# A change to a kernel

A Trainium2 kernel in raw Bass. Each change is traced through the code before it is run; then its result is given, and at the end why.

## The inputs

From the reference program:

~~~python
kernel_name = 'mk_xattn_ffn_d1_seqx_r4_0907f7'
~~~

The reference program's inputs, by name, type and shape:

~~~text
x: float32 [16, 112, 1024]
ctx_4096: float32 [16, 375, 1024]
L0_xattn_Wq: float32 [1024, 1024]
L0_xattn_Wk: float32 [1024, 256]
L0_xattn_Wv: float32 [1024, 256]
L0_xattn_Wo: float32 [1024, 1024]
L0_ffn_w1: float32 [3584, 1024]
L0_ffn_w1_scale: float32 [28, 8]
L0_ffn_w3: float32 [3584, 1024]
L0_ffn_w3_scale: float32 [28, 8]
L0_ffn_w2: float32 [1024, 3584]
L0_ffn_w2_scale: float32 [8, 28]
~~~

## The kernel

This version passes the check below. Parts that the changes do not touch are left out, as marked.

~~~python
def build_program(nc, x, ctx, wq, wk, wv, wo, w1, w1_scale, w3, w3_scale, w2, w2_scale, out):
    import concourse.bass as bass
    from concourse import mybir
    from contextlib import ExitStack
    f32, f32r = mybir.dt.float32, mybir.dt.float32r
    ALU, AX, ACT = mybir.AluOpType, mybir.AxisListType, mybir.ActivationFunctionType
    P = 128
    B, SQ, D = x.shape
    SK = ctx.shape[1]
    KV = wk.shape[1]
    HD = 32
    NKV = KV // HD
    J = D // KV
    NH = NKV * J
    R = P // HD
    NG = NKV // R
# ... lines 17 to 20 left out
    CK = 125
    NC = SK // CK
# ... lines 23 to 25 left out
    HALF = TOK // 2
    TB = HALF // 2
    NT_TOK = TOK // P
    NP = NI // 2
    KH = KT // 2
# ... lines 31 to 34 left out
    FB = 512
# ... lines 36 to 47 left out
    def sem(name):
        return top.enter_context(nc.semaphore(name))
    def split_product(pe, acc, lhs, rhs, first, last, onto=False):
# ... lines 51 to 56 left out
    def wait(eng, s, value):
        if not isinstance(value, int) or value > 0:
            eng.wait_ge(s, value)
    with top:
        ident = top.enter_context(nc.sbuf_tensor("ident", [P, P], f32))
        neghalf = top.enter_context(nc.sbuf_tensor("neghalf", [P, 1], f32))
        bank = [top.enter_context(nc.psum_tensor(f"bank{i}", [P, FB], f32)) for i in range(8)]
        hold = top.enter_context(nc.sbuf_tensor("hold", [1, 3], f32))
        consts = sem("consts")
        stash = top.enter_context(nc.sbuf_tensor("stash", [P, 12, D], f32))
# ... lines 67 to 73 left out
        S = stash[:, 6:8, :].rearrange("p a (c b n) -> p (a c) b n", c=2, n=P)
# ... lines 75 to 101 left out
        def load_tile(sp, t):
            slot = t % 2
# ... lines 104 to 129 left out
        def queries():
            with ExitStack() as st:
                def sb(name, shape, dt=f32):
                    return st.enter_context(nc.sbuf_tensor("q_" + name, shape, dt))
# ... lines 134 to 141 left out
                w_hi, w_lo = sem("q_w_hi"), sem("q_w_lo")
# ... lines 143 to 161 left out
                with nc.Block() as block:
# ... lines 163 to 219 left out
                    def _(dve):
                        def statistics(t):
                            slot = t % 2
# ... lines 223 to 231 left out
                            nc.vector.tensor_scalar(veps[:, slot:slot + 1], aggr[:, slot, 1:2],
                                                    EPS, None, ALU.add).then_inc(veps_done, 1)
# ... lines 234 to 238 left out
                        def split_w(g, k):
                            dve.wait_ge(w_hi, KT * g + k + 1)
                            to_lo(wcols(w_l, k, g), perm(wraw, g)[:, k], wcols(w_h, k, g)
                                  ).then_inc(w_lo, 1)
                        def split_x(grp, n):
                            dve.wait_ge(xT_hi, 2 * GB * grp + n + 1)
                            to_lo(xT_part(xT_l, grp, n),
                                  bank[n % 2][:, 0:4 * SQ].rearrange("p (k q) -> p k q", k=4),
                                  xT_part(xT_h, grp, n)).then_inc(xT_lo, 1)
# ... lines 248 to 278 left out
                    def _(act):
                        def split_w(g, k):
                            if g == 0:
                                act.wait_ge(w_loaded[k], 16)
                            else:
                                act.wait_ge(w_loaded[KT], 16 * KT)
                            nc.scalar.activation(wcols(w_h, k, g), perm(wraw, g)[:, k], ACT.Copy
                                                 ).then_inc(w_hi, 1)
                        def split_x(grp, n):
                            if n == 0:
                                wait(act, p_done, C * (grp - 1))
                            act.wait_ge(t_done, 2 * GB * grp + n + 1)
                            nc.scalar.activation(
                                xT_part(xT_h, grp, n),
                                bank[n % 2][:, 0:4 * SQ].rearrange("p (k q) -> p k q", k=4),
                                ACT.Copy).then_inc(xT_hi, 1)
# ... lines 295 to 311 left out
                    def _(pe):
                        def transposes(grp, n):
# ... lines 314 to 316 left out
                            for k in range(4):
                                kk = 4 * kh + k
                                last = pe.transpose(bank[n % 2][:, k * SQ:(k + 1) * SQ],
                                                    xn[:, s, kk * P:(kk + 1) * P],
                                                    ident[0:SQ, 0:SQ])
                            last.then_inc(t_done, 1)
# ... lines 323 to 325 left out
                        for grp in range(NGRP):
                            pe.wait_ge(xT_lo, 2 * GB * (grp + 1))
                            for c in range(C):
                                wait(pe, p_lo, C * grp + c - 1)
                                for k in range(KT):
                                    if grp == 0 and c % J == 0:
                                        pe.wait_ge(w_lo, KT * (c // J) + k + 1)
                                    last = split_product(
# ... lines 334 to 339 left out
                                last.then_inc(p_done, 1)
        def attention():
            with ExitStack() as st:
                def sb(name, shape, dt=f32):
                    return st.enter_context(nc.sbuf_tensor("a_" + name, shape, dt))
# ... lines 345 to 351 left out
                pr, prsum = sb("pr", [P, R, NC, J * SQ]), sb("prsum", [CK, R, J * SQ])
                o, l = sb("o", [P, NG, J * SQ]), sb("l", [P, NG, J * SQ])
                nm = sb("nm", [SQ, 2, NH])
                nm_h, nm_l = sb("nm_h", [NH, SQ], f32r), sb("nm_l", [NH, SQ], f32r)
                ones = sb("ones", [CK, HD])
                s_bank, st_bank, pj_bank = bank[0:2], bank[2:4], bank[4:6]
                o_bank, l_bank = bank[6], bank[7]
                w_hi, w_lo = sem("a_w_hi"), sem("a_w_lo")
# ... lines 360 to 362 left out
                v_done, v_out, v_moved = sem("a_v_done"), sem("a_v_out"), sem("a_v_moved")
# ... lines 364 to 368 left out
                st_done, exp_done, pv_done = sem("a_st_done"), sem("a_exp_done"), sem("a_pv_done")
                two_added, all_added = sem("a_two_added"), sem("a_all_added")
                sums_done, l_copied = sem("a_sums_done"), sem("a_l_copied")
                o_copied, l_inverted, o_scaled = sem("a_o_copied"), sem("a_l_inv"), sem("a_o_scaled")
                NT = 2 * NC
                NU = NG * NC * R
                STEPS, U0 = 32, 6
# ... lines 376 to 384 left out
                        at += 1
                    KV_OUT[at] = m
                HEADS, h0 = [], 0
                for s in range(STEPS):
                    n = 0 if s >= STEPS - 2 else 2 if s in (18, 24) else 1
# ... lines 390 to 396 stand in the diff
                def first(b):
                    return isinstance(b, int) and b == -3
                def kv_bank(par, m):
                    return pj_bank[(m + par) % 2]
                def t_bank(par, n):
# ... lines 402 to 404 left out
                def accumulated(eng, pb, m):
                    if m < NG:
                        eng.wait_ge(k_lo, NG * pb + m + 1)
                    else:
                        wait(eng, v_out, NC * pb + m - NG + 1)
                def cT_part(cT, par, n):
                    c, kh = n // 2, n % 2
                    return cT[:, 1 - par, 4 * kh:4 * kh + 4, c * CK:(c + 1) * CK]
# ... lines 413 to 427 left out
                with nc.Block() as block:
                    @block.sync
                    def _(sp):
# ... lines 431 to 435 left out
                        def body(i, par, trans, proj, score, attn):
# ... lines 437 to 449 left out
                            if isinstance(b, int) and b == B - 2:
                                sp.wait_ge(t_done, NT * B)
                                sp.wait_ge(v_moved, B)
# ... lines 453 to 467 left out
                        def load_stacks(i, par, b, g):
                            pb = b + 2
                            wait(sp, st_done, NU * b + NC * R * (g + 1))
# ... lines 471 to 481 left out
                        sp.wait_ge(pv_done, NC * NG * (B - 1))
# ... lines 483 to 486 left out
                    def _(pool):
# ... lines 488 to 494 left out
                        def add(b, g, last):
                            n = NG * b + g
                            pool.wait_ge(exp_done, R * (NC * n + 2 + last))
                            if last:
                                pool.wait_ge(two_added, n + 1)
                                pool.tensor_tensor(prsum[:], prsum[:], pr[0:CK, :, 2, :], ALU.add
                                                   ).then_inc(all_added, 1)
                            else:
                                wait(pool, sums_done, n)
                                pool.tensor_tensor(prsum[:], pr[0:CK, :, 0, :], pr[0:CK, :, 1, :],
                                                   ALU.add).then_inc(two_added, 1)
                        def scale(b, g):
                            n = NG * b + g
                            pool.wait_ge(o_copied, n + 1)
                            pool.wait_ge(l_inverted, J * (n + 1))
# ... lines 510 to 587 left out
                    def _(act):
                        act.wait_ge(wkv_loaded, 32)
                        def copy_out(b, g):
                            act.wait_ge(pv_done, NC * (NG * b + g + 1))
                            wait(act, o_stored[g], 16 * b)
                            nc.scalar.activation(o[:, g, :], o_bank[:, 0:J * SQ], ACT.Copy
                                                 ).then_inc(o_copied, 1)
# ... lines 595 to 599 left out
                        def body(i, par, trans, proj, score, attn):
                            b = 2 * i + par
                            pb, tb = b + 2, b + 3
                            for s in range(STEPS):
# ... lines 604 to 610 left out
                                if trans and s in T_STEP:
                                    n = T_STEP[s]
                                    act.wait_ge(t_done, NT * tb + n + 1)
                                    if n == 0:
                                        wait(act, v_done, NC * pb)
# ... lines 616 to 628 left out
                                if attn and 0 <= s - U0 < NU:
                                    u = s - U0
                                    g, c, r = u // (NC * R), u // R % NC, u % R
                                    act.wait_ge(st_done, NU * b + u + 1)
# ... lines 633 to 635 left out
                                    if r == 0:
                                        wait(act, pv_done, NC * (NG * b + g - 1) + c + 1)
                                        if c != 1:
                                            wait(act, all_added if c == 2 else two_added, NG * b + g)
                                    nc.scalar.activation(pr[0:CK, r, c, :],
                                                         st_bank[u % 2][0:CK, 0:J * SQ], ACT.Exp,
                                                         scale=SCALE).then_inc(exp_done, 1)
# ... lines 643 to 648 left out
                    def _(pe):
                        def sums(b, g):
                            pe.wait_ge(all_added, NG * b + g + 1)
                            wait(pe, l_copied, NG * b + g)
                            for r in range(R):
                                last = pe.matmul(l_bank[r * HD:(r + 1) * HD, 0:J * SQ], ones[:, :],
                                                 prsum[:, r, :], start=True, stop=True)
                            last.then_inc(sums_done, 1)
                        def body(i, par, trans, proj, score, attn):
                            b = 2 * i + par
                            sb_, pb, tb = b + 1, b + 2, b + 3
                            for s in range(STEPS):
# ... lines 661 to 670 left out
                                if attn and s == 0:
                                    pe.wait_ge(max_done, NH * (b + 1))
                                    done = NC * (b + 2)
                                    pe.wait_ge(v_out, min(done, NC * B) if isinstance(done, int)
                                               else done)
                                    pe.transpose(nm_bank(par)[0:NH, 0:SQ], nm[:, par, :],
                                                 ident[0:SQ, 0:SQ]).then_inc(nmT_done, 1)
                                if trans and s in T_STEP:
                                    n = T_STEP[s]
                                    c, kh = n // 2, n % 2
                                    if n == 0:
                                        pe.wait_ge(c_loaded[1 - par], 16 * NC * (i + 2 + par))
# ... lines 683 to 690 left out
                                    for k in range(4):
                                        kk = 4 * kh + k
                                        last = pe.transpose(t_bank(par, n)[:, k * CK:(k + 1) * CK],
                                                            ctx_in[:, 1 - par, c, kk * P:(kk + 1) * P],
                                                            ident[0:CK, 0:CK])
                                    last.then_inc(t_done, 1)
                                if proj and s in KV_AT:
                                    m, ks = KV_AT[s]
                                    if m == 0 and ks[0] == 0:
                                        if isinstance(b, int) and b == -2:
                                            pe.wait_ge(w_lo, KT)
                                            pe.wait_ge(ready, 4)
                                        pe.wait_ge(t_lo, NT * (pb + 1))
                                    elif ks[0] == 0:
                                        if trans:
                                            pe.wait_ge(t_lo, NT * tb + m)
                                        elif m == 1:
# ... lines 708 to 710 left out
                                    for k in ks:
                                        if m < NG:
                                            part = slice(m * P, (m + 1) * P)
                                            last = split_product(
# ... lines 715 to 718 left out
                                        else:
                                            keys = slice((m - NG) * CK, (m - NG + 1) * CK)
                                            last = split_product(
                                                pe, kv_bank(par, m)[0:CK, 0:KV],
# ... lines 723 to 725 left out
                                    if ks[-1] == KT - 1:
                                        last.then_inc(k_done if m < NG else v_done, 1)
                                if attn and 0 <= s - U0 < NU:
                                    u = s - U0
                                    g, c, r = u // (NC * R), u // R % NC, u % R
                                    if u == 0:
                                        pe.wait_ge(nm_loaded[par], 32 * (i + 1))
                                    wait(pe, exp_done, NU * b + u - 1)
                                    pe.matmul(st_bank[u % 2][0:CK, 0:J * SQ],
                                              kst[0:98, par, g * R + r, c * CK:(c + 1) * CK],
                                              qst[0:98, par, g * R + r, :], start=True, stop=True
                                              ).then_inc(st_done, 1)
                                if attn and s in SUMS:
                                    g, back = SUMS[s]
# ... lines 740 to 757 stand in the diff
            with ExitStack() as st:
                C = NG * J
                def sb(name, shape, dt=f32):
                    return st.enter_context(nc.sbuf_tensor(f"m_{name}", shape, dt))
                def s_(name):
# ... lines 763 to 769 left out
                w_hi, w_lo = s_("w_hi"), s_("w_lo")
# ... lines 771 to 775 left out
                o_bank, t_bank = bank[0:2], bank[2:4]
                with nc.Block() as block:
                    @block.sync
                    def _(sp):
# ... lines 780 to 782 left out
                        sp.wait_ge(w_lo, C)
# ... lines 784 to 810 left out
                    def _(act):
# ... lines 812 to 827 left out
                        act.wait_ge(wo_loaded, 16 * R * C)
# ... lines 829 to 840 left out
                    def _(dve):
# ... lines 842 to 845 left out
                        def residual_norm(t):
                            slot = t % 2
                            dve.wait_ge(x_loaded[slot], 16 * (t // 2 + 1))
                            wait(dve, res_stored[slot], 16 * (t // 2))
# ... lines 850 to 873 left out
                        for c in range(C):
                            dve.wait_ge(w_hi, c + 1)
                            to_lo(w_l[:, c, :], wo_raw[:, c, :], w_h[:, c, :]).then_inc(w_lo, 1)
# ... lines 877 to 885 left out
                    def _(pe):
# ... lines 887 to 891 left out
                        def products(t):
                            pe.wait_ge(a_lo, t + 1)
                            for n in range(2):
                                pe.wait_ge(y_done, 2 * t + n - 1)
                                for c in range(C):
                                    last = product(t % 2, n, c)
                                last.then_inc(o_done, 1)
                        def transposes(t):
                            pe.wait_ge(xn_done, t + 1)
                            for kh in range(2):
                                wait(pe, t_out, 2 * t + kh - 1)
                                for k in range(KH):
                                    last = pe.transpose(t_bank[kh][:, k * P:(k + 1) * P],
                                                        xn[:, t % 2, KH * kh + k, :], ident[:])
                                last.then_inc(t_done, 1)
                        pe.wait_ge(a_lo, 1)
                        for c in range(C):
                            pe.wait_ge(w_lo, c + 1)
                            for n in range(2):
                                last = product(0, n, c)
                                if c == C - 1:
                                    last.then_inc(o_done, 1)
# ... lines 914 to 917 left out
        def gate_up(xT):
            with ExitStack() as st:
                def sb(name, shape, dt=f32):
                    return st.enter_context(nc.sbuf_tensor("g_" + name, shape, dt))
                def s_(name):
                    return sem("g_" + name)
                XH, XL = sb("XH", [P, 7, KH, TB], f32r), sb("XL", [P, 7, KH, TB], f32r)
                WH, WL = sb("WH", [P, 7, KH, P], f32r), sb("WL", [P, 7, KH, P], f32r)
                su, Sh = sb("su", [P, 3, TB]), sb("Sh", [P, 4, TB])
                t1 = sb("t1", [P, KH, TB])
                raw_scaled, wT_made = s_("raw_scaled"), s_("wT_made")
                wT_stored = [s_("wT_stored0"), s_("wT_stored1")]
                wT_loaded = [s_("wT_loaded0"), s_("wT_loaded1")]
                x_loaded_, S_made, T_made = s_("x_loaded"), s_("S_made"), s_("T_made")
                w_hi, w_lo, x_hi, x_lo = s_("w_hi"), s_("w_lo"), s_("x_hi"), s_("x_lo")
                prod, first_out, summed = s_("prod"), s_("first_out"), s_("summed")
                silu_done, h_done, Sh_made = s_("silu"), s_("h_done"), s_("Sh_made")
# ... lines 935 to 943 stand in the diff
                T2 = xflat[:, 2 * D:4 * D].rearrange("p (i n) -> p i n", i=4)
# ... lines 945 to 952 stand in the diff
                    flat = hb[:, 1, :, :].rearrange("p a n -> p (a n)") if g == 0 else (
# ... lines 954 to 961 stand in the diff
                    else:
                        eng.wait_ge(wT_loaded[mi % 2], 16 * ((mi - NM) // 2 + 1))
                def hcols(g):
                    return slice(g * TB, (g + 1) * TB)
                with nc.Block() as block:
                    @block.sync
                    def _(sp):
# ... lines 969 to 971 left out
                        def load_wT(mi):
                            if mi >= NM + 2:
                                sp.wait_ge(w_lo, 7 * (mi - 1))
                                sp.wait_ge(S_made, 4 * (mi - 1))
                            else:
                                sp.wait_ge(w_lo, 7 * (mi - 1))
                                sp.wait_ge(S_made, 4 * (mi - 1))
                                for stored in wT_stored:
                                    sp.wait_ge(stored, 16 * NP)
                            sp.dma_start(wT[:, mi % 2], wt_scr[mi - NM]
                                         ).then_inc(wT_loaded[mi % 2], 16)
                        def store_h(P_):
                            g, p = P_ // NP, P_ % NP
                            sp.wait_ge(h_done, 4 * P_ + 4)
                            for i, b in ((0, H11), (2, H21), (5, H22)):
                                sp.dma_start(h_scr[i, :, p, hcols(g)], hb[:, P_ % 2, b, 0:TB]
                                             ).then_inc(h_stored[P_ % 2], 16)
                            for k, i in enumerate((4, 1, 3, 6)):
                                sp.wait_ge(Sh_made, 4 * P_ + k + 1)
                                sp.dma_start(h_scr[i, :, p, hcols(g)], Sh[:, k, :]
                                             ).then_inc(sh_stored, 16)
                        def load_raw2(p):
                            if p:
                                sp.wait_ge(w2T_made, 4 * p)
                            else:
                                sp.wait_ge(x_lo, 7 + 2)
                            cols = w2.rearrange("(c i) (p q n) -> p q i c n", i=BL, p=NP, q=Q4)
                            for q in range(Q4):
                                sp.dma_start(raw2[q * BL:(q + 1) * BL, :, :], cols[p, q]
                                             ).then_inc(raw2_loaded, 16)
                        def store_w2(p):
                            sp.wait_ge(w2T_made, 4 * p + 4)
                            for i, r, n in ((0, 0, 0), (2, 1, 0), (6, 1, 1)):
                                sp.dma_start(b_scr[i, :, p, :], w2T[:, r, n * FB:(n + 1) * FB]
# ... lines 1006 to 1013 left out
                        load_raw(sp, 2)
                        store_wT(1)
                        for mi in range(2 * NM):
                            if mi == 2:
                                sp.wait_ge(x_lo, 7)
# ... lines 1019 to 1036 stand in the diff
                    def _(pool):
                        def sums(mi):
                            r = [quarter(mi, a, b) for a in range(2) for b in range(2)]
# ... lines 1040 to 1051 stand in the diff
                            pool.tensor_tensor(s4, a12, s2, ALU.subtract).then_inc(S_made, 1)
                        def hidden_sums(P_):
                            h = hb[:, P_ % 2, :, 0:TB]
                            pool.wait_ge(h_done, 4 * P_ + 4)
                            wait(pool, sh_stored, 64 * P_)
                            pool.tensor_tensor(Sh[:, 0, :], h[:, H12, :], h[:, H22, :], ALU.add
                                               ).then_inc(Sh_made, 1)
                            pool.wait_ge(Sh_made, 4 * P_ + 1)
                            pool.tensor_tensor(Sh[:, 1, :], Sh[:, 0, :], h[:, H11, :], ALU.subtract
                                               ).then_inc(Sh_made, 1)
                            pool.tensor_tensor(Sh[:, 2, :], h[:, H11, :], h[:, H12, :], ALU.subtract
                                               ).then_inc(Sh_made, 1)
                            pool.wait_ge(Sh_made, 4 * P_ + 2)
                            pool.tensor_tensor(Sh[:, 3, :], h[:, H21, :], Sh[:, 1, :], ALU.subtract
                                               ).then_inc(Sh_made, 1)
                        def x_sums(g, last):
                            b11, b12, b21, b22 = (block_of(s, t) for s in range(2) for t in range(2))
                            if not last:
                                pool.wait_ge(x_loaded_, 16)
                                pool.tensor_tensor(t1[:, :, :], b12, b11, ALU.subtract
                                                   ).then_inc(T_made, 1)
                                pool.wait_ge(T_made, 4 * g + 1)
                                pool.wait_ge(wT_made, 4 * NM)
                                pool.tensor_tensor(t2(g), b22, t1[:, :, :], ALU.subtract
                                                   ).then_inc(T_made, 1)
# ... lines 1077 to 1083 stand in the diff
                            wait(pool, b_stored, 112 * p)
                            b11, b12, b21, b22 = (w2T[:, r, n * FB:(n + 1) * FB]
                                                  for r in range(2) for n in range(2))
                            pool.tensor_tensor(T2[:, 0, :], b12, b11, ALU.subtract
                                               ).then_inc(T2_made, 1)
                            pool.wait_ge(T2_made, 4 * p + 1)
# ... lines 1090 to 1098 left out
                        for mi in range(2 * NM):
                            if mi >= 2 and mi % 2 == 0:
                                hidden_sums(mi // 2 - 1)
                            if mi == NM - 2:
                                x_sums(1, False)
                            if mi == NM - 1:
                                x_sums(1, True)
                            if mi + 2 < 2 * NM:
                                sums(mi + 2)
                            if mi > NM and mi % 2 == 1:
                                down_sums((mi - NM) // 2)
                        hidden_sums(2 * NP - 1)
                    @block.scalar
                    def _(act):
# ... lines 1113 to 1120 left out
                                                         ).then_inc(raw_scaled, 1)
                        def scale_raw2(p):
                            act.wait_ge(raw2_loaded, 64 * (p + 1))
                            for d in range(KT):
                                part = raw2[:, 4 * d:4 * d + 4, :]
                                nc.scalar.activation(part, part, ACT.Copy,
# ... lines 1127 to 1142 stand in the diff
                            nc.scalar.activation(XH[:, i, :, :], x_source(g, i), ACT.Copy
                                                 ).then_inc(x_hi, 1)
                        def first_copy(mi):
# ... lines 1146 to 1154 stand in the diff
                            nc.scalar.activation(hb[:, P_ % 2, b, 0:TB], src, ACT.Silu
                                                 ).then_inc(silu_done, 1)
                        act.wait_ge(sc_placed, 3 * Q4)
                        scale_raw(0)
                        for i in range(3):
                            split_x(0, i)
                            split_w(0, i)
                        scale_raw(1)
                        for i in range(3, 7):
                            split_x(0, i)
                            split_w(0, i)
                        for mi in range(2 * NM):
                            P_, nxt = mi // 2, mi + 1 < 2 * NM
                            for i in range(7):
                                act.wait_ge(prod, 7 * mi + i + 1)
# ... lines 1170 to 1176 stand in the diff
                                        gate(P_, H11, A_[0][:, 0:TB])
                                if mi == NM - 1:
                                    split_x(1, i)
                                if nxt:
                                    split_w(mi + 1, i)
                                if mi % 2 == 0:
# ... lines 1183 to 1190 stand in the diff
                    @block.vector
                    def _(dve):
                        def make_wT(mi, n):
                            r, s = n // 2, n % 2
                            if n == 0:
                                dve.wait_ge(raw_scaled, 4 * mi + 4)
                                if mi >= 2:
                                    dve.wait_ge(wT_stored[mi % 2], 16 * (mi // 2))
                                    dve.wait_ge(w_hi, 7 * (mi - 1))
                                    dve.wait_ge(S_made, 4 * (mi - 1))
                            src = raw[:, :, :].rearrange("p (q r) (s b j) -> p r s b q j",
                                                         r=2, s=2, j=BL)[:, r, s]
                            dst = quarter(mi, r, s).rearrange("p b (q j) -> p b q j", j=BL)
                            nc.vector.transpose(dst, src).then_inc(wT_made, 1)
                        def make_w2T(p, n):
                            r, s = n // 2, n % 2
                            if n == 0:
                                dve.wait_ge(raw2_scaled, KT * (p + 1))
                                dve.wait_ge(x_lo, 14)
# ... lines 1210 to 1215 left out
                        def split_w(mi, i):
                            dve.wait_ge(w_hi, 7 * mi + i + 1)
                            to_lo(WL[:, i, :, :], w_source(mi, i), WH[:, i, :, :]).then_inc(w_lo, 1)
                        def split_x(g, i):
                            dve.wait_ge(x_hi, 7 * g + i + 1)
                            to_lo(XL[:, i, :, :], x_source(g, i), XH[:, i, :, :]).then_inc(x_lo, 1)
                        def x_sums(n):
                            b11, b12, b21, b22 = (block_of(s, t) for s in range(2) for t in range(2))
                            out, left, right = ((t1[:, :, :], b12, b11), (t2(0), b22, t1[:, :, :]),
                                                (b12, b22, b12), (b21, b21, t2(0)))[n]
                            if n == 1:
# ... lines 1227 to 1237 stand in the diff
                            dve.wait_ge(silu_done, 4 * P_ + n)
                            nc.vector.tensor_tensor(hb[:, P_ % 2, b, 0:TB], src,
                                                    hb[:, P_ % 2, b, 0:TB], ALU.mult
                                                    ).then_inc(h_done, 1)
                        for n in range(4):
                            make_wT(0, n)
                        x_sums(0)
# ... lines 1245 to 1258 stand in the diff
                            P_, up, nxt = mi // 2, mi % 2 == 1, mi + 1 < 2 * NM
                            for i in range(7):
                                dve.wait_ge(prod, 7 * mi + i + 1)
                                if i == 1:
                                    if up:
# ... lines 1264 to 1292 stand in the diff
                    def _(pe):
                        for mi in range(2 * NM):
                            g, P_, m = mi // NM, mi // 2, mi % 2
                            for i in range(7):
                                pe.wait_ge(w_lo, 7 * mi + i + 1)
                                if mi % NM == 0:
                                    pe.wait_ge(x_lo, 7 * g + i + 1)
                                if i == 0 and P_:
# ... lines 1301 to 1314 stand in the diff
                                    last = split_product(
                                        pe, OUT[i][m][:, 0:TB],
                                        (WH[:, i, k, :], WL[:, i, k, :]),
                                        (XH[:, i, k, :], XL[:, i, k, :]),
                                        FIRST[i] and k == 0, k == KH - 1, not FIRST[i])
                                last.then_inc(prod, 1)
        def down():
            with ExitStack() as st:
                def sb(name, shape, dt=f32):
                    return st.enter_context(nc.sbuf_tensor("d_" + name, shape, dt))
# ... lines 1325 to 1343 left out
                def rows(r, t):
                    out_rows, m = [], t * P
                    while m < (t + 1) * P:
                        n = min((t + 1) * P, (m // TB + 1) * TB) - m
                        out_rows.append((m - t * P, n, m // TB * HALF + r * TB + m % TB))
# ... lines 1349 to 1353 left out
                with nc.Block() as block:
# ... lines 1355 to 1435 left out
                    def _(dve):
# ... lines 1437 to 1445 left out
                        def out_tile(n):
# ... lines 1447 to 1458 left out
                            elif i == 1:
                                nc.vector.tensor_tensor(v, acc, v, ALU.add).then_inc(v_done, 1)
                                dve.wait_ge(v_done, n + 1)
                                into(0, 1, v).then_inc(c_done, 1)
                            elif i == 3:
                                nc.vector.tensor_tensor(v, acc, v, ALU.add).then_inc(v_done, 1)
# ... lines 1465 to 1474 left out
                    def _(pe):
                        for n in range(N):
# ... lines 1477 to 1484 left out
                            for p in range(NP):
# ... lines 1486 to 1488 left out
                                last = split_product(
# ... lines 1490 to 1520 left out
~~~

## The check

Each version is built for the chip and then run in the instruction-level simulator with its race detector on. The run must end, and the outputs must be finite and agree with the reference within bounds. A version can fail by a data race, a semaphore race, a deadlock, NaN or inf, wrong values, a read of memory that it has not written, or a refusal by the build. The simulator fills memory that was never written with NaN and refuses most reads of bytes that still belong to an earlier tile. The race detector takes semaphore waits and drains, with what follows from them, as order. Queue order serves between TensorE's matmuls and transposes, except in the row-tile case below; on another engine it does not order a compute instruction's write after an earlier compute instruction's read, whatever the distance. It also counts as data races, when nothing orders them, two engines on one PSUM bank and 32-partition quadrant, reads included; two matmuls from different row tiles of one tiling mode into one bank and quadrant; and two Pool instructions in which different Q7 cores both read or both write the same 16 partitions, the cores being counted from each operand's start partition. A wait on an engine's compute instruction covers its earlier compute instructions. Most reads of SBUF or PSUM bytes last written under another tensor's name are refused, padding included.

## Change 1, to the kernel above

~~~diff
--- before.py
+++ after.py
@@ -390,7 +390,7 @@
                     HEADS.append(range(h0, h0 + n))
                     h0 += n
                 assert h0 == NH
-                PV = {U0 + R * (NC * g + c + 1) + 1: (g, c) for g in range(NG) for c in range(NC)}
+                PV = {U0 + R * NC * (g + 1) + 1: g for g in range(NG)}
                 SUMS = {2: (1, 1), 22: (0, 0)}
                 INV = {25: (0, 0), 27: (0, 1), 28: (0, 2), 31: (0, 3),
                        5: (1, 0), 8: (1, 1), 11: (1, 2), 14: (1, 3)}
@@ -740,18 +740,18 @@
                                     if not (isinstance(b, int) and b < back):
                                         sums(b - back, g)
                                 if attn and s in PV:
-                                    g, c = PV[s]
-                                    if c == 0:
-                                        wait(pe, o_copied, NG * b + g)
-                                        pe.wait_ge(v_moved, b + 1)
-                                    pe.wait_ge(exp_done, NU * b + R * (NC * g + c + 1))
-                                    for r in range(R):
-                                        h = (g * R + r) * HD
-                                        last = pe.matmul(
-                                            o_bank[r * HD:(r + 1) * HD, 0:J * SQ],
-                                            v[:, par, c, h:h + HD], pr[0:CK, r, c, :],
-                                            start=c == 0, stop=c == NC - 1)
-                                    last.then_inc(pv_done, 1)
+                                    g = PV[s]
+                                    wait(pe, o_copied, NG * b + g)
+                                    pe.wait_ge(v_moved, b + 1)
+                                    for c in range(NC):
+                                        pe.wait_ge(exp_done, NU * b + R * (NC * g + c + 1))
+                                        for r in range(R):
+                                            h = (g * R + r) * HD
+                                            last = pe.matmul(
+                                                o_bank[r * HD:(r + 1) * HD, 0:J * SQ],
+                                                v[:, par, c, h:h + HD], pr[0:CK, r, c, :],
+                                                start=c == 0, stop=c == NC - 1)
+                                        last.then_inc(pv_done, 1)
                         each(pe, body)
                         sums(B - 1, 1)
         def mixing(xT):
@@ -935,9 +935,9 @@
                 raw2_loaded, raw2_scaled = s_("raw2_loaded"), s_("raw2_scaled")
                 w2T_made, T2_made = s_("w2T_made"), s_("T2_made")
                 NM = 2 * NP
-                A_, B_, C_ = [bank[0], bank[3]], [bank[1], bank[4]], [bank[2], bank[5]]
-                OUT = [A_, B_, A_, B_, C_, B_, C_]
-                FIRST = [True, True, False, False, True, False, False]
+                A_, B_, C_, D_ = ([bank[j], bank[j + 4]] for j in range(4))
+                OUT = [A_, B_, D_, C_, A_, B_, C_]
+                FIRST = [True, True, True, True, False, True, False]
                 H11, H12, H21, H22 = range(4)
                 xflat = xT[:, :, :].rearrange("p b n -> p (b n)")
                 w2T = xflat[:, 0:2 * D].rearrange("p (r n) -> p r n", r=2)
@@ -945,8 +945,8 @@
                 def quarter(mi, r, s):
                     return wT[:, mi % 2, r, KH * s:KH * s + KH, :]
                 def w_source(mi, i):
-                    return (quarter(mi, 0, 0), S[:, 1, :, :], quarter(mi, 0, 1), S[:, 2, :, :],
-                            S[:, 0, :, :], quarter(mi, 1, 1), S[:, 3, :, :])[i]
+                    return (quarter(mi, 0, 0), S[:, 1, :, :], S[:, 2, :, :], S[:, 0, :, :],
+                            quarter(mi, 0, 1), quarter(mi, 1, 1), S[:, 3, :, :])[i]
                 def block_of(s, t):
                     return xT[:, KH * s:KH * s + KH, t * TB:(t + 1) * TB]
                 def t2(g):
@@ -954,8 +954,8 @@
                         raw[:, :, :].rearrange("p c n -> p (c n)"))
                     return flat[:, 0:KH * TB].rearrange("p (k n) -> p k n", k=KH)
                 def x_source(g, i):
-                    return (block_of(0, 0), t2(g), block_of(1, 0), block_of(0, 1),
-                            t1[:, :, :], block_of(1, 0), block_of(1, 1))[i]
+                    return (block_of(0, 0), t2(g), block_of(0, 1), t1[:, :, :],
+                            block_of(1, 0), block_of(1, 0), block_of(1, 1))[i]
                 def wait_wT(eng, mi):
                     if mi < NM:
                         eng.wait_ge(wT_made, 4 * mi + 4)
@@ -1019,18 +1019,18 @@
                                 for s, stored in enumerate(xT_stored):
                                     sp.wait_ge(stored, 16 * ((MT + s) // 2))
                                 sp.dma_start(xT[:, :, :], x_scr).then_inc(x_loaded_, 16)
+                            if mi >= 2 and mi % 2 == 0:
+                                store_h(mi // 2 - 1)
                             if mi >= NM + 2 and mi % 2 == 0:
                                 store_w2((mi - NM) // 2 - 1)
+                            if mi >= NM - 1 and mi % 2 == 1 and mi + 1 < 2 * NM:
+                                load_raw2((mi + 1 - NM) // 2)
                             if NM <= mi + 2 < 2 * NM:
                                 load_wT(mi + 2)
-                            if mi >= 2 and mi % 2 == 0:
-                                store_h(mi // 2 - 1)
                             if mi + 2 < NM:
                                 store_wT(mi + 2)
                                 if mi + 3 < NM:
                                     load_raw(sp, mi + 3)
-                            if mi >= NM and mi % 2 == 0:
-                                load_raw2((mi - NM) // 2)
                         store_w2(NP - 1)
                         store_h(2 * NP - 1)
                     @block.gpsimd
@@ -1040,12 +1040,12 @@
                             a11, a12, a21, a22 = r
                             s1, s2, s3, s4 = (S[:, k, :, :] for k in range(4))
                             wait_wT(pool, mi)
-                            wait(pool, w_lo, 7 * (mi - 1) + 5)
+                            wait(pool, w_lo, 7 * (mi - 1) + 4)
                             pool.tensor_tensor(s1, a21, a22, ALU.add).then_inc(S_made, 1)
                             wait(pool, w_lo, 7 * (mi - 1) + 2)
                             pool.wait_ge(S_made, 4 * mi + 1)
                             pool.tensor_tensor(s2, s1, a11, ALU.subtract).then_inc(S_made, 1)
-                            wait(pool, w_lo, 7 * (mi - 1) + 4)
+                            wait(pool, w_lo, 7 * (mi - 1) + 3)
                             pool.tensor_tensor(s3, a11, a21, ALU.subtract).then_inc(S_made, 1)
                             wait(pool, w_lo, 7 * (mi - 1) + 7)
                             pool.wait_ge(S_made, 4 * mi + 2)
@@ -1077,7 +1077,7 @@
                                 pool.tensor_tensor(b12, b22, b12, ALU.subtract).then_inc(T_made, 1)
                             else:
                                 pool.wait_ge(T_made, 4 * g + 2)
-                                pool.wait_ge(x_lo, 7 * g + 3)
+                                pool.wait_ge(x_lo, 7 * g + 5)
                                 pool.tensor_tensor(b21, b21, t2(g), ALU.subtract).then_inc(T_made, 1)
                         def down_sums(p):
                             pool.wait_ge(w2T_made, 4 * p + 4)
@@ -1127,16 +1127,16 @@
                                                      scale=sc2[:, d, p:p + 1]
                                                      ).then_inc(raw2_scaled, 1)
                         def split_w(mi, i):
-                            if i in (0, 2, 5):
+                            if i in (0, 4, 5):
                                 wait_wT(act, mi)
                             else:
-                                act.wait_ge(S_made, 4 * mi + {1: 2, 3: 3, 4: 1, 6: 4}[i])
+                                act.wait_ge(S_made, 4 * mi + {1: 2, 2: 3, 3: 1, 6: 4}[i])
                             wait(act, prod, 7 * (mi - 1) + i + 1)
                             nc.scalar.activation(WH[:, i, :, :], w_source(mi, i), ACT.Copy
                                                  ).then_inc(w_hi, 1)
                         def split_x(g, i):
-                            if i in (1, 3, 4, 5):
-                                act.wait_ge(T_made, 4 * g + {1: 2, 3: 3, 4: 1, 5: 4}[i])
+                            if i in (1, 2, 3, 5):
+                                act.wait_ge(T_made, 4 * g + {1: 2, 2: 3, 3: 1, 5: 4}[i])
                             if g:
                                 act.wait_ge(x_loaded_, 16)
                                 act.wait_ge(prod, 7 * (NM - 1) + i + 1)
@@ -1146,9 +1146,11 @@
                             P_ = mi // 2
                             act.wait_ge(prod, 7 * mi + 1)
                             if mi % 2 == 0:
-                                wait(act, h_done, 4 * P_)
+                                wait(act, h_done, 4 * (P_ - 1) + 2)
+                                wait(act, summed, 5 * (mi - 1) + 3)
                             else:
-                                act.wait_ge(silu_done, 4 * P_ + 3)
+                                act.wait_ge(silu_done, 4 * P_ + 2)
+                                act.wait_ge(summed, 5 * (mi - 1) + 3)
                             nc.scalar.activation(su[:, 0, :], A_[mi % 2][:, 0:TB], ACT.Copy
                                                  ).then_inc(first_out, 1)
                         def gate(P_, b, src):
@@ -1170,7 +1172,7 @@
                                 if i == 0:
                                     first_copy(mi)
                                 if mi % 2 == 0:
-                                    if i == 2:
+                                    if i == 4:
                                         if P_ >= 2:
                                             act.wait_ge(h_stored[P_ % 2], 48 * (P_ // 2))
                                             act.wait_ge(Sh_made, 4 * (P_ - 1))
@@ -1183,8 +1185,8 @@
                                     if i in (4, 5, 6):
                                         act.wait_ge(summed, 5 * mi + i - 1)
                                         gate(P_, {4: H22, 5: H21, 6: H12}[i],
-                                             su[:, {4: 2, 5: 0, 6: 1}[i], :])
-                                if i == 1 and mi + 2 < NM:
+                                             su[:, {4: 0, 5: 2, 6: 1}[i], :])
+                                if i == 2 and mi + 2 < NM:
                                     scale_raw(mi + 2)
                                 if i == 3 and mi >= NM and mi % 2 == 0:
                                     scale_raw2((mi - NM) // 2)
@@ -1227,11 +1229,10 @@
                                 dve.wait_ge(T_made, 1)
                             if n == 3:
                                 dve.wait_ge(T_made, 2)
-                                dve.wait_ge(x_lo, 3)
+                                dve.wait_ge(x_lo, 5)
                             nc.vector.tensor_tensor(out, left, right, ALU.subtract
                                                     ).then_inc(T_made, 1)
                         def add(mi, slot, acc, other):
-                            dve.wait_ge(first_out, mi + 1)
                             nc.vector.tensor_tensor(su[:, slot, :], acc[mi % 2][:, 0:TB],
                                                     su[:, other, :], ALU.add).then_inc(summed, 1)
                         def hidden(P_, b, src, n):
@@ -1245,14 +1246,16 @@
                         split_x(0, 0)
                         split_w(0, 0)
                         x_sums(1)
-                        for i in (1, 2):
-                            split_x(0, i)
-                            split_w(0, i)
+                        split_x(0, 1)
+                        split_w(0, 1)
                         x_sums(2)
+                        split_x(0, 2)
+                        split_w(0, 2)
                         for n in range(4):
                             make_wT(1, n)
-                        x_sums(3)
                         for i in range(3, 7):
+                            if i == 5:
+                                x_sums(3)
                             split_x(0, i)
                             split_w(0, i)
                         for mi in range(2 * NM):
@@ -1264,29 +1267,31 @@
                                         dve.wait_ge(silu_done, 4 * P_ + 4)
                                     else:
                                         wait(dve, h_done, 4 * P_)
+                                    dve.wait_ge(first_out, mi + 1)
                                     add(mi, 1, B_, 0)
+                                elif i == 2:
+                                    dve.wait_ge(summed, 5 * mi + 1)
+                                    add(mi, 2, D_, 1)
                                 elif i == 3:
-                                    add(mi, 2, B_, 0)
                                     dve.wait_ge(summed, 5 * mi + 2)
-                                elif i == 4:
-                                    add(mi, 2, C_, 2)
+                                    add(mi, 0, C_, 2)
+                                elif i == 4 and up:
+                                    hidden(P_, H11, A_[1][:, 0:TB], 1)
                                 elif i == 5:
                                     dve.wait_ge(summed, 5 * mi + 3)
-                                    add(mi, 0, B_, 0)
+                                    add(mi, 2, B_, 2)
                                 elif i == 6:
                                     add(mi, 1, C_, 1)
-                                elif i == 2 and up:
-                                    hidden(P_, H11, A_[1][:, 0:TB], 1)
                                 if mi == NM - 1:
                                     split_x(1, i)
                                 if nxt:
                                     split_w(mi + 1, i)
                                 if up and i >= 4:
                                     dve.wait_ge(summed, 5 * mi + i - 1)
-                                    b, slot = ((H22, 2), (H21, 0), (H12, 1))[i - 4]
+                                    b, slot = ((H22, 0), (H21, 2), (H12, 1))[i - 4]
                                     hidden(P_, b, su[:, slot, :], i - 2)
-                                if 2 <= i <= 5 and mi + 2 < NM:
-                                    make_wT(mi + 2, i - 2)
+                                if i >= 3 and mi + 2 < NM:
+                                    make_wT(mi + 2, i - 3)
                                 if i < 4 and mi >= NM and up:
                                     make_w2T((mi - NM) // 2, i)
                     @block.tensor
@@ -1301,14 +1306,12 @@
                                     pe.wait_ge((silu_done, h_done)[m], 4 * (P_ - 1) + 1)
                                 elif i == 1:
                                     wait(pe, summed, 5 * (mi - 2) + 4)
-                                elif i == 2:
+                                elif i == 3:
+                                    wait(pe, summed, 5 * (mi - 2) + 5)
+                                elif i == 4:
                                     pe.wait_ge(first_out, mi + 1)
-                                elif i == 3:
+                                elif i == 5:
                                     pe.wait_ge(summed, 5 * mi + 1)
-                                elif i == 4:
-                                    wait(pe, summed, 5 * (mi - 2) + 5)
-                                elif i == 5:
-                                    pe.wait_ge(summed, 5 * mi + 2)
                                 elif i == 6:
                                     pe.wait_ge(summed, 5 * mi + 3)
                                 for k in range(KH):
~~~

### Trace

1. Hunks, in order.
- `PV` becomes one step per group g instead of one per (g, c).
- The PE PV body loops c inside; `o_bank`, `pr`, `v`, `exp_done`, `o_copied`, `v_moved`, `pv_done`.
- `A_..D_` take banks (0,4),(1,5),(2,6),(3,7); `OUT` and `FIRST` are reordered.
- `w_source` and `x_source` are permuted.
- SP loop: `store_h` moves first, and `load_raw2` moves to odd mi from NM-1, before `load_wT`.
- Pool: `w_lo` thresholds in `sums`; last x sum waits `x_lo` 7g+5 instead of 7g+3.
- ACT: wait tables, `first_copy` waits, gate positions, `scale_raw` position.
- DVE: `x_sums(3)` waits `x_lo` 5; sums, `hidden`, `make_wT` move.
- PE: waits per i.

2. PV steps. `pr` uses chunk 2 as the last, so NC = 3; R = 4, U0 = 6, NG = 2 with SUMS over g = 0, 1. PV lands at s = 19 and s = 31, inside 32 steps. Does ACT block? Exp of u = 12 (s = 18) waits `pv_done` at 6b+1, now supplied at PE step 19. Before it PE issues score u = 13, which needs `exp_done` of 24b+12, that is exps 0 to 11 only. The PV waits are 24b+4, +8, +12. No cycle in the printed lines; the projection waits in lines 683-690 and 708-710 are left out.

3. Group 1: PV at s = 31 waits `exp_done` 24b+24, exps through u = 23 (s = 29), and `o_copied` 2b+1. The next batch's u = 0 exp waits `pv_done` 6b+4 with the new b, the first chunk of that PV. The increments keep the (g, c) order, so every consumer's count means the same thing. Each r writes its own quadrant with `start=c == 0`; the PSUM page of the Trainium skill makes the zero region bank × quadrant, so interleaved r groups do not clear each other.

4. Algebra of the seven products. i=0: A = M1, su0 = M1. i=1: B = M6, su1 = M1+M6. i=2: D = M7, su2 = su1+M7. i=3: C = M5, su0 = C+su2. i=4: A accumulates q01·b21. i=5: is M6 counted twice in `add(mi, 2, B_, 2)`? `FIRST[5]` is True, so B restarts with M4 alone: su2 = U3+M4. i=6: `FIRST[6]` False, C = M5+M3, su1 = U2+M5+M3. The four results are right, and slots 0, 2, 1 go to H22, H21, H12 in both ACT and DVE.

5. Bank reuse. B at i=5 waits `summed` 5mi+1, its read at i=1. C at i=6 waits 5mi+3, its read at i=3. A at i=4 waits `first_out` mi+1. Two mi later: B at i=1 waits 5(mi-2)+4, D at i=2 is covered by that (its read is number 2), C at i=3 waits 5(mi-2)+5, A at i=0 waits the H11 reader. PE's bank accesses are ordered.

6. su slots. `first_copy` overwrites su0: odd mi waits `silu_done` 4P+2 (H11, then H22 from su0) and `summed` 5(mi-1)+3; even mi waits `h_done` 4(P-1)+2, where hidden H22 is number 2. su1 at i=1 waits all four gates or hiddens. su2 is rewritten after that same wait. In-place adds at i=3, 5, 6 follow waits on `summed` 2 and 3. These hold.

7. S and w. S1 is product 3, so its reuse waits 7(mi-1)+4; S2 product 1, 2; S3 product 2, 3; S4 product 6, 7. ACT's table {1:2, 2:3, 3:1, 6:4} agrees with the order s1 to s4. `wait_wT` covers i = 0, 4, 5.

8. x for g = 0. Product 4 reads the old b21, product 5 the T4 written over it. DVE calls `x_sums(3)` at i = 5, after `x_lo` 5, meaning product 4's split has read it. ACT's `split_x(0,5)` waits `T_made` 4. Product 2 waits `T_made` 3, issued before `split_x(0,2)` on DVE. No cycle.

9. x for g = 1 on Pool. At mi = NM-1 the last sum runs: `pool.wait_ge(x_lo, 7 * g + 5)` = 12, then `pool.tensor_tensor(b21, b21, t2(g), ...)`. It reads t2(1), which is the front of `raw` (`flat` for g != 0). Question: who may overwrite `raw` by then?

10. `load_raw2(0)` now runs on SP at mi = NM-1 (NM is even), and waits only `x_lo` 7+2 = 9. That threshold is product 1's split of g = 1, the one that reads `x_source(1,1)` = t2(1). The allocation of `raw2` is left out, but the threshold guards nothing else printed: indices 0 and 1 read b11 and t2(1), and an xT place would need 14. So the printed line indicates that `raw2` lies over `raw`, at least over t2(1).

11. What stood between before? At mi = NM, SP first ran `load_wT(NM+2)`, waiting `w_lo` 7(NM+1). DVE raises that at mi = NM-1, i = 6, after `split_x(1,5)`, which waits `x_hi`, whose ACT instruction waits `T_made` 8. So T4 had finished reading t2(1) before the raw2 load. That order came from `load_wT`.

12. What stands between now? SP's earlier waits: at mi = NM-2, `load_wT(NM)` needs `w_lo` 7(NM-1), `S_made` 4(NM-1) and the stores; `store_h` there needs `h_done` of an earlier pair. None speaks of `T_made` 8. After `x_lo` 9 SP issues the raw2 DMAs, while Pool must still see `x_lo` 12 before its read. DVE reaches index 4 only after three more products. The DMA write and Pool's read of t2(1) are unordered, and on most schedules the write starts first, spoiling T4.

13. Remaining places. `load_raw2(p)` for p > 0 waits `w2T_made` 4p, made by DVE at mi = NM+2p-1, i < 4; the raw2 scaling it needs is at the preceding even mi, so SP is not stuck ahead of `load_wT`. `store_h` moving first waits `h_done` of a finished pair. `make_wT` over i = 3 to 6 keeps its four calls, and `scale_raw` at i = 2 precedes them.

14. Weighing: attention, algebra, banks and su close. The early `load_raw2(0)` has kept the threshold 7+2 while the last reader of t2(1) is Pool's T4 behind `x_lo` 12. The caveat is the unseen placement of `raw2`, strongly implied by that threshold. The forecast is a data race on the `raw` bytes between SP's raw2 load and Pool's last x sum, with wrong values only as its consequence.

Verdict before the run: it fails with a data race (chance of passing: 14 in 100).

### Result

The version failed with a data race.

~~~text
RaceCondition: Single-core race (core 0)
READ(stash) without proper synchronization with prior op WRITE(stash) that updates g_raw2_loaded to 16, but this READ only waited on g_raw2_loaded >= 0. The prior op is SDMA packets on HWDGE queue of SP (qSPDynamicHW) engines 0,1,2,3,4,5,6,7,8,9,10,11,12,13,14,15 (#751 on engine 0).
Prior Instruction I-9214 :  SP DMACopy wait:S[g_x_lo]>=9 out=[dt.float32@stash_set:[[12288, 32], [64, 32], [1, 64]]] in=[dt.float32@in_L0_ffn_w2_set:[[3584, 32], [114688, 32], [1, 64]]] queue=qSPDynamicHW mode=Copy oob_is_err=True cce_op=AluOpType.bypass single_packet=False ant_dge_precooked=True  update:S[g_raw2_loaded]+=16
Current Instruction I-10142 :  PL TensorTensor wait:S[g_x_lo]>=12 out=[dt.float32@xT_set+3584:[[7168, 128], [896, 4], [1, 448]]] in=[dt.float32@xT_set+3584:[[7168, 128], [896, 4], [1, 448]], dt.float32@stash_set:[[12288, 128], [1, 1792]]] op=AluOpType.subtract  update:S[g_T_made]++1
~~~

## Trying a fix

Steps 9 to 12 found this: the prior line is SP's `raw2` DMA behind `g_x_lo` 9, the current line Pool's T4 `b21` subtraction behind 12, both on `stash`. The repair must order that Pool instruction, the eighth `T_made` increment, before `load_raw2(0)` issues its DMA.

~~~diff
--- before.py
+++ after.py
@@ -996,4 +996,5 @@
                             else:
                                 sp.wait_ge(x_lo, 7 + 2)
+                                sp.wait_ge(T_made, 8)
                             cols = w2.rearrange("(c i) (p q n) -> p q i c n", i=BL, p=NP, q=Q4)
                             for q in range(Q4):
~~~

`T_made` 8 is raised by the last reader of t2(1), so the DMA follows it. The new risk is a deadlock, since SP now waits before `load_wT(NM + 1)`. T4 needs `x_lo` 12, hence products and weight splits that use only wT of NM, already loaded at NM-2, and Pool sums up to NM. No printed wait there needs the blocked load. Later reordered weight loads and bank reads could still hide a second fault, though the recount finds none. Chance of passing: 87 in 100.

The patched version passed the check.

The run confirms that no race or deadlock remains in the simulator; the patched version was not run on a chip. It cures the fault and keeps the early place of the load. What it gives up is a start before the last x sum. The kept `x_lo` 9 is implied by `T_made` 8. "products and weight splits that use only wT of NM" is false: those products use the weights of NM-1.

## Why change 1 failed

The deciding rule, that engines run in parallel and order only through semaphores, is on the architecture page of the Trainium skill. The 9 was already too low in the passing kernel, where the sum waited 10; the `w_lo` wait of `load_wT(NM + 2)`, ahead of the load on SP, protected it. A chip would be harmed: w2 data can replace t2(1) before the subtraction. The resulting values were not run.

The trace in hindsight. The forecast was right, and for the right cause. Steps 9 to 12 decided it. Step 10 inferred from the threshold that `raw2` overlies t2(1), since the placement is left out; the message settles this: both accesses start at the front of `stash` and overlap there.

Step 3 is false in one number: "waits `pv_done` 6b+4 with the new b". The wait is NC·(NG·b - 1) + 1 = 6b-2 in the new b; 6b+4 is that count in the old b. The conclusion, the first chunk of the group 1 PV, stands. Step 6 calls the add at i=3 in-place, but `add(mi, 0, C_, 2)` reads slot 2 and writes slot 0; only those at i=5 and i=6 are in place, and the waits it cites still cover all three. Step 2's left-out projection waits raised no fault in the failing run or in that of the patched version.

To carry over. When a DMA load into reused memory is moved earlier in its queue, list every remaining reader of those bytes and check that the load's own wait, or one still ahead of it in its queue, covers each of them, directly or through what follows from it, because a neighbouring instruction's wait may have been supplying the order.
